# Two-layer pairwise embedding interaction network with a three-layer top MLP

A Trainium2 kernel in raw Bass, and a series of changes to it. Each change is traced through the code, then its result is given.

The kernel scores 512 samples in four tiles of 128. GpSimd gathers 26 embedding rows per sample, VectorE transposes them into `ex` and forms pair products in `prod`, and TensorE multiplies `prod` by the block-diagonal `bd` to get moments in `ps[0]` to `ps[3]`. Before and during tile 0, the interaction weights are folded on VectorE and transposed through `ps[4]` to `ps[7]`, and the dense inputs' share of the first top layer is put in `hd`. ScalarE evacuates the A moments into `TA` and `PTA`, VectorE the B moments into `TB` and `PTB`, and TensorE then runs the two interaction layers and the top layers. Every cross-engine order comes from explicit semaphores, and the counts of those used in every tile grow with the tile.

## The inputs

The reference program's inputs, by name, type and shape:

~~~text
dense_ctx: float32 [512, 16]
ids: int32 [512, 26]
tbl_0: float32 [125000, 32]
tbl_1: float32 [1250, 32]
tbl_2: float32 [12500, 32]
tbl_3: float32 [125000, 32]
tbl_4: float32 [125000, 32]
tbl_5: float32 [12500, 32]
tbl_6: float32 [12500, 32]
tbl_7: float32 [125000, 32]
tbl_8: float32 [12500, 32]
tbl_9: float32 [125000, 32]
tbl_10: float32 [12500, 32]
tbl_11: float32 [125000, 32]
tbl_12: float32 [125000, 32]
tbl_13: float32 [1250, 32]
tbl_14: float32 [1000, 32]
tbl_15: float32 [1250, 32]
tbl_16: float32 [12500, 32]
tbl_17: float32 [12500, 32]
tbl_18: float32 [1250, 32]
tbl_19: float32 [1250, 32]
tbl_20: float32 [1000, 32]
tbl_21: float32 [1000, 32]
tbl_22: float32 [1000, 32]
tbl_23: float32 [1250, 32]
tbl_24: float32 [1250, 32]
tbl_25: float32 [1250, 32]
W_top1: float32 [272, 512]
b_top1: float32 [512]
W_top2: float32 [512, 256]
b_top2: float32 [256]
W_top3: float32 [256, 1]
L0_rec_W1: float32 [128, 26, 26]
L0_rec_b1: float32 [128]
L0_rec_W2: float32 [128, 128, 26]
L0_rec_b2: float32 [128]
~~~

## The kernel

This version passes the check below.

~~~python
import concourse.bass as bass
from concourse import mybir
from contextlib import ExitStack
B, F, K, H = 512, 26, 32, 128
P = 128
TILES = B // P
Q = P // K
CH = P // Q
NA, NB = 14, 12
HA, HB = NA // 2, NB // 2
ONE = F
NF = F + 1
WA, WB = 3, 2
SA, SB = WA + 1, WB + 1
QA, QB = HA * SA, HB * SB + HB // 2
IA, IB = 2 * QA, 2 * QB
PA = IA + HA * HA
PBO = IB + 1 + HB * HB
RB = PBO + NB
CROSS = PA + PBO
PAIRS = CROSS + NB * NA
PK = 64
XA, XB = HA + WA, HB + WB
EB = 2 * XA
EW = EB + 2 * XB
COL_ONE, COL_B = NA, NA + 1
GB = NB // 2
D_IN, M1, M2 = 16, 512, 256
EG = 4
NE = CH // EG
PARTS = ((0, 8), (8, 24))
L1_AT = 2
BANK = 512
def pair_columns():
    half_a = [(x, (x + s - WA) % HA) for s in range(SA) for x in range(HA)]
    half_b = [(x, (x + s) % HB) for s in range(SB) for x in range(HB)] + [(x, x + SB) for x in range(HB // 2)]
    shifted = lambda pairs, f: [(x + f, y + f) for x, y in pairs]
    across = lambda f, n: [(f + x, f + n + y) for x in range(n) for y in range(n)]
    a = half_a + shifted(half_a, HA) + across(0, HA)
    b = shifted(half_b, NA) + shifted(half_b, NA + HB) + [(ONE, ONE)] + across(NA, HB)
    return a + b + [(a, NA + b) for b in range(NB) for a in range(NA)]
def build(nc, ids, tables, w1_xy, w1_yx, w2, b2, dense, wt1, bt1, wt2, bt2, wt3, ident_in, out):
    fp32, i32 = mybir.dt.float32, mybir.dt.int32
    ALU, ACT = mybir.AluOpType, mybir.ActivationFunctionType
    ctx = ExitStack()
    with ctx:
        def sb(name, shape, dt=fp32):
            return ctx.enter_context(nc.sbuf_tensor(name, shape, dt))
        def sem(name):
            return ctx.enter_context(nc.semaphore(name))
        idx = sb("idx", [P, TILES, F], i32)
        rows = sb("rows", [P, F, K])
        ex = sb("ex", [P, CH, EW])
        bd = sb("bd", [P, CH, Q, NF])
        prod = sb("prod", [P, CH, PA + RB])
        TA = sb("TA", [PA, 1 + NB, P])
        TB = sb("TB", [RB, NA + 1, P])
        PTA = sb("PTA", [PK + IA, HA, P])
        PTB = sb("PTB", [PK + IB + 1, HB, P])
        gram = sb("gram", [GB * NA, 2, P])
        w1a = sb("w1a", [H, PAIRS])
        w1b = sb("w1b", [H, PAIRS])
        w1s = sb("w1s", [H, PAIRS])
        w2s = sb("w2s", [H, F, H])
        Fw = sb("Fw", [H, F, CROSS])
        Fa = sb("Fa", [H, 2 * XA, NB, 2 * XA])
        Fb = sb("Fb", [H, 2 * XB, 2 * XB, NA])
        Fa1 = sb("Fa1", [H, XA, XA, HA])
        Fa2 = sb("Fa2", [H, XA, HA, XA])
        Fb1 = sb("Fb1", [H, XB, XB, HB])
        Fb2 = sb("Fb2", [H, XB, HB, XB])
        wA = sb("wA", [PA, NB, H])
        wB = sb("wB", [PBO, NA, H])
        wPA = sb("wPA", [PK + IA, HA, H])
        wPB = sb("wPB", [PK + IB + 1, HB, H])
        v1 = sb("v1", [P, 4, H])
        ident = sb("identity", [P, P])
        b2s = sb("b2s", [H, 1])
        b2k = sb("b2k", [H, 1])
        den = sb("den", [D_IN, B])
        t1 = sb("t1", [P, 3, M1])
        t2 = sb("t2", [P, M1 // P, M2])
        t3 = sb("t3", [P, M2 // P])
        c1 = sb("c1", [P, M1 // P])
        c2 = sb("c2", [P, M2 // P])
        Z = sb("Z", [P, 2, P])
        hd = sb("hd", [P, M1 // P, B])
        h1 = sb("h1", [P, M1 // P, P])
        h2 = sb("h2", [P, M2 // P, P])
        Y = sb("Y", [1, B])
        scrap = sb("scrap", [1, 1])
        ps = [ctx.enter_context(nc.psum_tensor(f"ps{i}", [P, BANK], fp32)) for i in range(8)]
        psA, psB = ps[0:2], ps[2:4]
        psZ = ps[5], ps[4]
        psH1, psH2 = ps[6:8]
        psY = psH2[0:1, M2:M2 + P]
        psV = ps[3]
        ids_in, pairs_in, ident_in_sb = sem("ids_in"), sem("pairs_in"), sem("identity_in")
        W2_CUTS = ((NA, NA + 4), (NA + 4, F), (0, NA // 2), (NA // 2, NA))
        w2_in = [sem(f"w2_part{n}_in") for n in range(len(W2_CUTS))]
        top_in = sem("top_in")
        a_rows, b_rows = sem("a_rows_gathered"), sem("b_rows_gathered")
        a_taken, b_taken = sem("a_rows_transposed"), sem("b_rows_transposed")
        b2_in, b2_ready = sem("b2_in"), sem("b2_ready")
        cleared, ones_set, gap_set = sem("cleared"), sem("ones_set"), sem("gaps_set")
        w1_sum, w1_ready = sem("w1_summed"), sem("w1_ready")
        f_done = sem("f_in_psum")
        f_kept = [sem("f_in_sbuf_by_act"), sem("f_in_sbuf_by_dve")]
        tr_done = sem("transposed_in_psum")
        tr_kept = [sem("transposed_in_sbuf_by_act"), sem("transposed_in_sbuf_by_dve")]
        v_done, v_kept = sem("z1_weights_in_psum"), sem("z1_weights_in_sbuf")
        a_wrapped, b_wrapped = sem("a_fields_repeated"), sem("b_fields_repeated")
        bd_a, bd_b = sem("a_fields_in_block_diagonal"), sem("b_fields_in_block_diagonal")
        a_prods, b_prods = sem("a_products_ready"), sem("b_products_ready")
        hd_done, hd_kept, h1_sum = sem("dense_part_in_psum"), sem("dense_part_in_sbuf"), sem("h1_summed")
        a_mom_done, b_mom_done = sem("a_moments_in_psum"), sem("b_moments_in_psum")
        a_mom_kept, b_mom_kept = sem("a_moments_in_sbuf"), sem("b_moments_in_sbuf")
        a1_a2_copies, fold_copies, fold_step = sem("a1_a2_copies"), sem("fold_copies"), sem("fold_step")
        inner_folded, w_folded = sem("inner_weights_folded"), sem("mixed_weights_folded")
        gram_in = sem("gram_in")
        z_done, z_kept = sem("z_in_psum"), sem("z_in_sbuf")
        h1_done, h1_kept = sem("h1_in_psum"), sem("h1_in_sbuf")
        h2_done, h2_kept = sem("h2_in_psum"), sem("h2_in_sbuf")
        y_done, y_kept = sem("y_in_psum"), sem("y_in_sbuf")
        out_done = sem("out_written")
        by_dve = [n % 2 == 1 and n < 14 for n in range(F)]
        taken = lambda n: sum(d == by_dve[n] for d in by_dve[:n + 1])
        f_order = list(range(NA, F)) + list(range(NA))
        def in_banks(slots):
            return [slots[i:i + 4] for i in range(0, len(slots), 4)]
        early = in_banks([("PB", j) for j in range(NA, F)]) + in_banks([("PA", j) for j in range(NA)])
        late = in_banks([("A", j) for j in range(NA, F)]) + in_banks([("B", j) for j in range(NA)])
        banks = early + late
        weights_by_dve = [n >= len(early) and (n - len(early)) % 2 == 1 for n in range(len(banks))]
        weights_taken = lambda n: sum(d == weights_by_dve[n] for d in weights_by_dve[:n + 1])
        block = ctx.enter_context(nc.Block())
        def view(tensor, start, steps):
            base = tensor[:]
            return bass.AP(base.tensor, base.offset + start, [list(base.ap[0])] + ([[s, n] for s, n in steps if n > 1] or [[1, 1]]))
        def diagonal(copy, q, first, width, lo, n, col):
            part = slice(q * K, (q + 1) * K)
            src = ex[part, :, first:first + 2 * width].rearrange("p c (u f) -> p c u f", u=2)[:, :, :, lo:lo + n]
            return copy(bd[part, :, q, col:col + 2 * n].rearrange("p c (u f) -> p c u f", u=2), src)
        def take_f(copy, n):
            j, bank = f_order[n], ps[n % 8]
            copy(Fw[:, j, :], bank[:, 0:CROSS])
            if j < NA:
                mixed = bank[:, CROSS:PAIRS].rearrange("h (b u a) -> h b u a", b=NB, u=2)
                to = Fa[:, j // HA * XA + WA + j % HA].rearrange("h b (u a) -> h b u a", u=2)
                copy(to[:, :, :, 0:WA], mixed[:, :, :, HA - WA:])
                return copy(to[:, :, :, WA:], mixed)
            j -= NA
            mixed = bank[:, CROSS:PAIRS].rearrange("h (u b a) -> h u b a", u=2, a=NA)
            to = Fb[:, j // HB * XB + j % HB].rearrange("h (u b) a -> h u b a", u=2)
            copy(to[:, :, HB:, :], mixed[:, :, 0:WB, :])
            return copy(to[:, :, 0:HB, :], mixed)
        def take_moments(copy, kind, k):
            def put(dst, rows, start, n, col):
                src = (psA if kind == "A" else psB)[k % 2][0:rows, 0:EG * Q * NF]
                return copy(dst[start:start + rows].rearrange("p j (q c) -> p c q j", q=Q)[:, k * EG:(k + 1) * EG],
                            src.rearrange("p (c q j) -> p c q j", c=EG, q=Q)[:, :, :, col:col + n])
            if kind == "A":
                put(TA, PA, 0, 1 + NB, COL_ONE)
                put(PTA, IA, 0, HA, 0)
                return put(PTA, IA, PK, HA, HA)
            put(TB, RB, 0, NA + 1, 0)
            put(PTB, IB + 1, 0, HB, COL_B)
            return put(PTB, IB + 1, PK, HB, COL_B + HB)
        def take_weights(copy, n):
            src = ps[4 + n % 4][:].rearrange("p (s h) -> p s h", h=H)
            runs = []
            for s, (kind, j) in enumerate(banks[n]):
                if kind == "A":
                    place = (wA, 0, PA, j - NA)
                elif kind == "B":
                    place = (wB, 0, PBO, j)
                elif kind == "PA":
                    place = (wPA, j // HA * PK, IA, j % HA)
                else:
                    place = (wPB, (j - NA) // HB * PK, IB + 1, (j - NA) % HB)
                if runs and runs[-1][1][:3] == place[:3]:
                    runs[-1][2] += 1
                else:
                    runs.append([s, place, 1])
            for s, (dst, start, rows, at), count in runs:
                i = copy(dst[start:start + rows, at:at + count, :], src[0:rows, s:s + count, :])
            return i
        @block.sync
        def _(sp):
            sp.dma_start(idx[:], ids.rearrange("(t p) f -> p t f", p=P)).then_inc(ids_in, 16)
            for n, (lo, hi) in enumerate(W2_CUTS):
                sp.dma_start(w2s[:, lo:hi, :], w2[:, lo:hi, :]).then_inc(w2_in[n], 16)
            sp.dma_start(t1[:, 0:2, :], wt1[0:2 * P, :].rearrange("(s p) n -> p s n", p=P)).then_inc(top_in, 16)
            sp.dma_start(t1[0:D_IN, 2, :], wt1[2 * P:2 * P + D_IN, :]).then_inc(top_in, 16)
            sp.dma_start(t2[:], wt2.rearrange("(s p) n -> p s n", p=P)).then_inc(top_in, 16)
            sp.dma_start(t3[:], wt3).then_inc(top_in, 16)
            sp.dma_start(c1[:], bt1).then_inc(top_in, 16)
            sp.dma_start(c2[:], bt2).then_inc(top_in, 16)
            sp.dma_start(den[:], dense).then_inc(top_in, 16)
            with sp.Fori(NE, NE * TILES + 1, NE) as count:
                sp.wait_ge(b_mom_kept, count)
                sp.wait_ge(z_kept, count)
                for b in range(NB):
                    sp.dma_start(gram[b % GB * NA:(b % GB + 1) * NA, b // GB, :],
                                 TB[PBO + b:PBO + b + 1, 0:NA, :]).then_inc(gram_in, 16)
            sp.wait_ge(y_kept, TILES)
            sp.dma_start(out, Y[:]).then_inc(out_done, 16)
            sp.wait_ge(out_done, 16)
        @block.gpsimd
        def _(pool):
            for t in (PTA, PTB):
                nc.gpsimd.memset(t[32:PK], 0.0).then_inc(gap_set, 1)
            pool.wait_ge(ids_in, 16)
            for t in range(TILES):
                for f in range(F):
                    if t > 0 and f == 0:
                        pool.wait_ge(a_taken, t)
                    if t > 0 and f == NA:
                        pool.wait_ge(b_taken, t)
                    nc.gpsimd.indirect_dma_start(
                        rows[:, f, :], None, tables[f],
                        bass.IndirectOffsetOnAxis(ap=idx[:, t, f:f + 1], axis=0),
                    ).then_inc(a_rows if f < NA else b_rows, 16)
        @block.vector
        def _(dve):
            nc.vector.memset(bd[:], 0.0).then_inc(cleared, 1)
            dve.wait_ge(pairs_in, 32)
            nc.vector.tensor_tensor(w1s[:], w1a[:], w1b[:], ALU.add).then_inc(w1_sum, 1)
            dve.wait_ge(w1_sum, 1)
            for c, step, n in ((WA * HA, QA, HA), (PA, QB, HB), (PA + IB, 1, 1)):
                for_both = [(step, 2), (1, n)] if n > 1 else [(1, 1)]
                nc.vector.tensor_copy(view(w1s, c, for_both), view(w1a, c, for_both)).then_inc(w1_ready, 1)
            nc.vector.memset(prod[:, :, PA + IB:PA + IB + 1], 1.0).then_inc(ones_set, 1)
            dve.wait_ge(cleared, 1)
            for q in range(Q):
                nc.vector.memset(bd[q * K:(q + 1) * K, :, q, COL_ONE:COL_ONE + 1], 1.0).then_inc(ones_set, 1)
            for t in (wPA, wPB):
                nc.vector.memset(t[32:PK], 0.0).then_inc(ones_set, 1)
            for n in range(F):
                if by_dve[n]:
                    dve.wait_ge(f_done, n + 1)
                    take_f(nc.vector.tensor_copy, n).then_inc(f_kept[1], 1)
            dve.wait_ge(b2_in, 16)
            nc.vector.tensor_scalar(b2k[:], b2s[:], float(K), None, ALU.mult).then_inc(b2_ready, 1)
            def circle(c0, chunks, col, e0, wrap, shifts, n):
                return nc.vector.tensor_tensor(
                    view(prod, c0 * (PA + RB) + col, [(PA + RB, chunks), (n, shifts), (1, n)]),
                    view(ex, c0 * EW + e0, [(EW, chunks), (0, shifts), (1, n)]),
                    view(ex, c0 * EW + e0 - wrap, [(EW, chunks), (1, shifts), (1, n)]), ALU.mult)
            def across(c0, chunks, col, e0, e1, n):
                return nc.vector.tensor_tensor(
                    view(prod, c0 * (PA + RB) + col, [(PA + RB, chunks), (n, n), (1, n)]),
                    view(ex, c0 * EW + e0, [(EW, chunks), (1, n), (0, n)]),
                    view(ex, c0 * EW + e1, [(EW, chunks), (0, n), (1, n)]), ALU.mult)
            def halves(lo, hi, width):
                first = 0 if width == XA else EB
                return ex[:, :, first:first + 2 * width].rearrange("p c (u f) -> p c u f", u=2)[:, :, :, lo:hi]
            def arrive_a(t):
                dve.wait_ge(a_rows, 16 * NA * t + 16 * NA)
                for u in range(2):
                    i = nc.vector.transpose(ex[:, :, u * XA + WA:(u + 1) * XA].rearrange("p c f -> p f c"),
                                            rows[:, u * HA:(u + 1) * HA, :])
                i.then_inc(a_taken, 1)
            def part_a(t, used):
                dve.wait_ge(a_taken, t + 1)
                nc.vector.tensor_copy(halves(0, WA, XA), halves(HA, XA, XA)).then_inc(a_wrapped, 1)
                if used is not None:
                    dve.wait_ge(b_mom_done, used)
                for q in range(Q):
                    diagonal(nc.vector.tensor_copy, q, 0, XA, WA, HA, 0).then_inc(bd_a, 1)
                across(0, CH, IA, WA, XA + WA, HA)
                dve.wait_ge(a_wrapped, t + 1)
                for u in range(2):
                    i = circle(0, CH, u * QA, u * XA + WA, WA, SA, HA)
                i.then_inc(a_prods, 1)
            def part_b(t):
                dve.wait_ge(b_rows, 16 * NB * t + 16 * NB)
                for u in range(2):
                    i = nc.vector.transpose(ex[:, :, EB + u * XB:EB + u * XB + HB].rearrange("p c f -> p f c"),
                                            rows[:, NA + u * HB:NA + (u + 1) * HB, :])
                i.then_inc(b_taken, 1)
                dve.wait_ge(b_taken, t + 1)
                nc.vector.tensor_copy(halves(HB, XB, XB), halves(0, WB, XB)).then_inc(b_wrapped, 1)
                dve.wait_ge(b_wrapped, t + 1)
                for c0, chunks in PARTS:
                    c = slice(c0, c0 + chunks)
                    nc.vector.tensor_copy(prod[:, c, PA + PBO:PA + RB].rearrange("p c (u f) -> p c u f", u=2),
                                          halves(0, HB, XB)[:, c])
                    across(c0, chunks, PA + IB + 1, EB, EB + XB, HB)
                    for u in range(2):
                        e0, col = EB + u * XB, PA + u * QB
                        circle(c0, chunks, col, e0, 0, SB, HB)
                        i = nc.vector.tensor_tensor(
                            prod[:, c0:c0 + chunks, col + SB * HB:col + QB], ex[:, c0:c0 + chunks, e0:e0 + SB],
                            ex[:, c0:c0 + chunks, e0 + SB:e0 + HB], ALU.mult)
                    i.then_inc(b_prods, 1)
                dve.wait_ge(bd_a, Q * t + Q)
                dve.wait_ge(bd_b, Q * t + Q)
                dve.wait_ge(a_prods, t + 1)
                dve.wait_ge(b_prods, len(PARTS) * t + len(PARTS))
            def first_layer(t):
                dve.wait_ge(h1_done, t + 1)
                nc.vector.tensor_tensor(h1[:], psH1[:].rearrange("p (m n) -> p m n", n=P),
                                        hd[:, :, bass.ds(t * P, P)], ALU.add).then_inc(h1_sum, 1)
                dve.wait_ge(h1_sum, t + 1)
                nc.vector.tensor_scalar(h1[:], h1[:], 0.0, None, ALU.max).then_inc(h1_kept, 1)
            def add(to, steps, source, start, source_steps):
                dst = view(Fw, to, steps)
                return nc.vector.tensor_tensor(dst, dst, view(source, start, source_steps), ALU.add)
            def fold_a(base, n_j, source, start, sj, sx, sy, second):
                full = SA - second
                at, shift = (WA * sx, sy) if not second else (WA * sy, sx)
                return add(base, [(CROSS, n_j), (HA, full), (1, HA)],
                           source, start + at, [(sj, n_j), (shift, full), (sx + sy, HA)])
            def fold_b(base, n_j, source, start, sj, sx, sy, second):
                shift = sy if second else sx
                add(base + second * HB, [(CROSS, n_j), (HB, SB - second), (1, HB)],
                    source, start + second * shift, [(sj, n_j), (shift, SB - second), (sx + sy, HB)])
                return add(base + SB * HB, [(CROSS, n_j), (1, HB // 2)],
                           source, start + SB * shift, [(sj, n_j), (sx + sy, HB // 2)])
            by_half = lambda t, n: t[:].rearrange("h (u j) b a -> h u j (b a)", u=2)
            AJ, BJ = NB * 2 * XA, 2 * XB * NA
            def fold_inside_b(second):
                fold_b((NA + HB) * CROSS + PA, HB, Fb1, 0, 1, XB * HB, HB, second)
                return fold_b(NA * CROSS + PA + QB, HB, Fb2, 0, XB, HB * XB, 1, second)
            def fold_inside_a(second):
                fold_a(HA * CROSS, HA, Fa1, 0, 1, XA * HA, HA, second)
                return fold_a(QA, HA, Fa2, 0, XA, HA * XA, 1, second)
            def fold_mixed_a(second):
                for u in range(2):
                    fold_a(NA * CROSS + u * QA, NB, Fa, u * XA * (AJ + 1), 2 * XA, AJ, 1, second)
                first, other = ((1, HA), (AJ, HA)) if second else ((AJ, HA), (1, HA))
                return add(NA * CROSS + IA, [(CROSS, NB), (HA, HA), (1, HA)], Fa,
                           (XA + WA) * AJ + WA if second else WA * AJ + XA + WA, [(2 * XA, NB), first, other])
            def fold_mixed_b(second):
                for u in range(2):
                    fold_b(PA + u * QB, NA, Fb, u * XB * (BJ + NA), 1, BJ, NA, second)
                first, other = ((NA, HB), (BJ, HB)) if second else ((BJ, HB), (NA, HB))
                return add(PA + IB + 1, [(CROSS, NA), (HB, HB), (1, HB)], Fb,
                           XB * BJ if second else XB * NA, [(1, NA), first, other])
            dve.wait_ge(f_kept[0], sum(not d for d in by_dve[:NB]))
            dve.wait_ge(f_kept[1], sum(by_dve[:NB]))
            nc.vector.tensor_copy(by_half(Fb, XB)[:, :, HB:XB], by_half(Fb, XB)[:, :, 0:WB])
            b_across = Fw[:, NA:F, PA + IB + 1:CROSS]
            for u, to in enumerate((Fb1, Fb2)):
                src = b_across[:, u * HB:(u + 1) * HB].rearrange("h j (x y) -> h j x y", y=HB)
                nc.vector.tensor_copy(to[:, 0:HB, 0:HB, 0:HB], src)
                if u == 0:
                    nc.vector.tensor_copy(to[:, 0:HB, HB:XB, :], src[:, :, 0:WB, :])
                else:
                    nc.vector.tensor_copy(to[:, 0:HB, :, HB:XB], src[:, :, :, 0:WB])
                i = nc.vector.tensor_copy(to[:, HB:XB, 0:HB, 0:HB], src[:, 0:WB])
            i.then_inc(fold_copies, 1)
            dve.wait_ge(fold_copies, 1)
            fold_inside_b(0).then_inc(fold_step, 1)
            dve.wait_ge(fold_step, 1)
            fold_inside_b(1).then_inc(inner_folded, 1)
            arrive_a(0)
            part_a(0, None)
            dve.wait_ge(f_kept[0], F - sum(by_dve))
            dve.wait_ge(f_kept[1], sum(by_dve))
            nc.vector.tensor_copy(by_half(Fa, XA)[:, :, 0:WA], by_half(Fa, XA)[:, :, HA:XA]).then_inc(fold_copies, 1)
            fold_mixed_b(0)
            dve.wait_ge(a1_a2_copies, 1)
            fold_inside_a(0).then_inc(fold_step, 1)
            dve.wait_ge(fold_copies, 2)
            dve.wait_ge(fold_step, 2)
            fold_inside_a(1).then_inc(inner_folded, 1)
            fold_mixed_a(0).then_inc(fold_step, 1)
            def take_b_moments(k, count):
                dve.wait_ge(b_mom_done, count)
                take_moments(nc.vector.tensor_copy, "B", k).then_inc(b_mom_kept, 1)
            part_b(0)
            dve.wait_ge(fold_step, 3)
            for k in range(NE):
                take_b_moments(k, k + 1)
                if k == 0:
                    fold_mixed_a(1)
                if k == 1:
                    fold_mixed_b(1).then_inc(w_folded, 1)
            arrive_a(1)
            for n in range(len(banks)):
                if weights_by_dve[n]:
                    dve.wait_ge(tr_done, n + 1)
                    take_weights(nc.vector.tensor_copy, n).then_inc(tr_kept[1], 1)
            part_a(1, NE)
            part_b(1)
            for k in range(NE):
                take_b_moments(k, NE + k + 1)
                if k == L1_AT + 1:
                    first_layer(0)
            with dve.Fori(2, TILES) as t:
                arrive_a(t)
                part_a(t, NE * t)
                part_b(t)
                for k in range(NE):
                    take_b_moments(k, NE * t + (k + 1))
                    if k == L1_AT + 1:
                        first_layer(t - 1)
            first_layer(TILES - 1)
        @block.scalar
        def _(act):
            act.dma_start(w1a[:], w1_xy).then_inc(pairs_in, 16)
            act.dma_start(w1b[:], w1_yx).then_inc(pairs_in, 16)
            act.dma_start(ident[:], ident_in).then_inc(ident_in_sb, 16)
            act.dma_start(b2s[:], b2).then_inc(b2_in, 16)
            for n in range(F):
                if not by_dve[n]:
                    act.wait_ge(f_done, n + 1)
                    take_f(nc.scalar.copy, n).then_inc(f_kept[0], 1)
            act.wait_ge(f_kept[1], sum(by_dve))
            act.wait_ge(f_kept[0], F - sum(by_dve))
            for u, to in enumerate((Fa1, Fa2)):
                src = Fw[:, u * HA:(u + 1) * HA, IA:PA].rearrange("h j (x y) -> h j x y", y=HA)
                main = to[:, :, WA:, :] if u == 0 else to[:, :, :, WA:]
                nc.scalar.copy(main[:, WA:], src)
                if u == 0:
                    nc.scalar.copy(to[:, WA:, 0:WA, :], src[:, :, HA - WA:, :])
                else:
                    nc.scalar.copy(to[:, WA:, :, 0:WA], src[:, :, :, HA - WA:])
                i = nc.scalar.copy(main[:, 0:WA], src[:, HA - WA:])
            i.then_inc(a1_a2_copies, 1)
            act.wait_ge(v_done, 1)
            for s, n in enumerate((PA, PBO, GB * NA, GB * NA)):
                i = nc.scalar.copy(v1[0:n, s, :], psV[0:n, s * H:(s + 1) * H])
            i.then_inc(v_kept, 1)
            def take_a_moments(k, count):
                act.wait_ge(a_mom_done, count)
                take_moments(nc.scalar.copy, "A", k).then_inc(a_mom_kept, 1)
            def take_z(s, count):
                act.wait_ge(z_done, count)
                nc.scalar.activation(Z[:, s, :], psZ[s][:, 0:P], ACT.Identity,
                                     bias=b2k[:] if s else 0.0).then_inc(z_kept, NE // 2)
            def take_h2(t):
                act.wait_ge(h2_done, t + 1)
                for m in range(M2 // P):
                    i = nc.scalar.activation(h2[:, m, :], psH2[:, m * P:(m + 1) * P], ACT.Relu, bias=c2[:, m:m + 1])
                i.then_inc(h2_kept, 1)
            def take_y(t):
                act.wait_ge(y_done, t + 1)
                nc.scalar.copy(Y[:, bass.ds(t * P, P)], psY).then_inc(y_kept, 1)
            def take_weights_of(group):
                for n in group:
                    if not weights_by_dve[n]:
                        act.wait_ge(tr_done, n + 1)
                        take_weights(nc.scalar.copy, n).then_inc(tr_kept[0], 1)
            def diagonal_b(t):
                act.wait_ge(b_taken, t + 1)
                for q in range(Q):
                    diagonal(nc.scalar.copy, q, EB, XB, 0, HB, COL_B).then_inc(bd_b, 1)
            act.wait_ge(ones_set, 1 + Q + 2)
            take_weights_of(range(len(early)))
            act.wait_ge(top_in, 7 * 16)
            for m in range(M1 // P):
                act.wait_ge(hd_done, m + 1)
                nc.scalar.activation(hd[:, m, :], ps[4 + m][:], ACT.Identity, bias=c1[:, m:m + 1]).then_inc(hd_kept, 1)
            act.wait_ge(gap_set, 2)
            act.wait_ge(cleared, 1)
            act.wait_ge(v_kept, 1)
            nc.scalar.copy(scrap[:], v1[0:1, 0, 0:1]).then_inc(z_kept, NE)
            diagonal_b(0)
            for k in range(NE):
                take_a_moments(k, k + 1)
            take_weights_of(range(len(early), len(banks)))
            act.wait_ge(b2_ready, 1)
            take_z(1, 1)
            take_z(0, 2)
            with act.Fori(0, TILES - 1) as t:
                diagonal_b(t + 1)
                for k in range(NE):
                    take_a_moments(k, NE * t + (NE + k + 1))
                take_h2(t)
                take_z(1, 2 * t + 3)
                take_y(t)
                take_z(0, 2 * t + 4)
            take_h2(TILES - 1)
            take_y(TILES - 1)
        @block.tensor
        def _(pe):
            pe.wait_ge(w1_ready, 3)
            for n, j in enumerate(f_order):
                for m, (lo, hi) in enumerate(W2_CUTS):
                    if j == lo:
                        pe.wait_ge(w2_in[m], 16)
                if n >= 8:
                    pe.wait_ge(f_kept[by_dve[n - 8]], taken(n - 8))
                nc.tensor.matmul(ps[n % 8][:, 0:PAIRS], w2s[:, j, :], w1s[:],
                                 start=True, stop=True).then_inc(f_done, 1)
            pe.wait_ge(ident_in_sb, 16)
            pe.wait_ge(f_kept[0], F - sum(by_dve))
            pe.wait_ge(f_kept[1], sum(by_dve))
            for s, (c, n) in enumerate(((0, PA), (PA, PBO), (CROSS, GB * NA), (CROSS + GB * NA, GB * NA))):
                i = nc.tensor.transpose(psV[0:n, s * H:(s + 1) * H], w1s[:, c:c + n], ident[:])
            i.then_inc(v_done, 1)
            def moments(k, tile, reuse):
                if k == 0:
                    pe.wait_ge(bd_a, Q * tile + Q)
                    pe.wait_ge(bd_b, Q * tile + Q)
                    pe.wait_ge(a_prods, tile + 1)
                for n, (c0, _) in enumerate(PARTS):
                    if k * EG == c0:
                        pe.wait_ge(b_prods, len(PARTS) * tile + (n + 1))
                for bank, col, n, done, kept in ((psA[k % 2], 0, PA, a_mom_done, a_mom_kept),
                                                 (psB[k % 2], PA, RB, b_mom_done, b_mom_kept)):
                    if reuse is not None:
                        pe.wait_ge(kept, reuse)
                    for e in range(EG):
                        c = k * EG + e
                        i = nc.tensor.matmul(bank[0:n, e * Q * NF:(e + 1) * Q * NF], prod[:, c, col:col + n],
                                             bd[:, c, :, :], start=True, stop=True)
                    i.then_inc(done, 1)
            def z2_layer(t):
                pe.wait_ge(a_mom_kept, NE * t + NE)
                pe.wait_ge(b_mom_kept, NE * t + NE)
                pe.wait_ge(z_kept, NE * t + NE)
                terms = ([(wA[:, j, :], TA[:, 1 + j, :]) for j in range(NB)] +
                         [(wB[:, j, :], TB[0:PBO, j, :]) for j in range(NA)] +
                         [(wPA[:, j, :], PTA[:, j, :]) for j in range(HA)] +
                         [(wPB[:, j, :], PTB[:, j, :]) for j in range(HB)])
                for n, (w, x) in enumerate(terms):
                    i = nc.tensor.matmul(psZ[1][:, 0:P], w, x, start=(n == 0), stop=(n == len(terms) - 1))
                i.then_inc(z_done, 1)
            def z1_layer(t):
                nc.tensor.matmul(psZ[0][:, 0:P], v1[0:PA, 0, :], TA[:, 0, :], start=True, stop=False)
                nc.tensor.matmul(psZ[0][:, 0:P], v1[0:PBO, 1, :], TB[0:PBO, NA, :], start=False, stop=False)
                pe.wait_ge(gram_in, 16 * NB * t + 16 * NB)
                for s in range(2):
                    i = nc.tensor.matmul(psZ[0][:, 0:P], v1[0:GB * NA, 2 + s, :], gram[:, s, :],
                                         start=False, stop=(s == 1))
                i.then_inc(z_done, 1)
            def layer1(t):
                pe.wait_ge(z_kept, NE * t + 2 * NE)
                for m in range(M1 // P):
                    o, cols = psH1[:, m * P:(m + 1) * P], slice(m * P, (m + 1) * P)
                    nc.tensor.matmul(o, t1[:, 1, cols], Z[:, 1, :], start=True, stop=False)
                    i = nc.tensor.matmul(o, t1[:, 0, cols], Z[:, 0, :], start=False, stop=True)
                i.then_inc(h1_done, 1)
            def layer2(t):
                pe.wait_ge(h1_kept, t + 1)
                for m in range(M2 // P):
                    for s in range(M1 // P):
                        i = nc.tensor.matmul(psH2[:, m * P:(m + 1) * P], t2[:, s, m * P:(m + 1) * P], h1[:, s, :],
                                             start=(s == 0), stop=(s == M1 // P - 1))
                i.then_inc(h2_done, 1)
            def layer3(t):
                pe.wait_ge(h2_kept, t + 1)
                for s in range(M2 // P):
                    i = nc.tensor.matmul(psY, t3[:, s:s + 1], h2[:, s, :], start=(s == 0), stop=(s == M2 // P - 1))
                i.then_inc(y_done, 1)
            def transpose_weights(group):
                for n in group:
                    if n >= 4:
                        pe.wait_ge(tr_kept[weights_by_dve[n - 4]], weights_taken(n - 4))
                    for s, (kind, j) in enumerate(banks[n]):
                        c, m = {"A": (0, PA), "B": (PA, PBO), "PA": (0, IA), "PB": (PA, IB + 1)}[kind]
                        i = nc.tensor.transpose(ps[4 + n % 4][0:m, s * H:(s + 1) * H], Fw[:, j, c:c + m], ident[:])
                    i.then_inc(tr_done, 1)
            in_b = len(in_banks(range(NB)))
            pe.wait_ge(inner_folded, 1)
            transpose_weights(range(in_b))
            pe.wait_ge(inner_folded, 2)
            transpose_weights(range(in_b, len(early)))
            pe.wait_ge(tr_kept[0], len(early))
            pe.wait_ge(top_in, 7 * 16)
            for m in range(M1 // P):
                nc.tensor.matmul(ps[4 + m][:], t1[0:D_IN, 2, m * P:(m + 1) * P], den[:],
                                 start=True, stop=True).then_inc(hd_done, 1)
            pe.wait_ge(v_kept, 1)
            pe.wait_ge(ones_set, 1 + Q + 2)
            for k in range(NE):
                moments(k, 0, k - 1 if k >= 2 else None)
            pe.wait_ge(w_folded, 1)
            pe.wait_ge(hd_kept, M1 // P)
            transpose_weights(range(len(early), len(banks)))
            for kept, by in ((tr_kept[0], False), (tr_kept[1], True)):
                pe.wait_ge(kept, sum(d == by for d in weights_by_dve))
            z2_layer(0)
            z1_layer(0)
            with pe.Fori(0, TILES - 1) as t:
                for k in range(NE):
                    moments(k, t + 1, NE * t + (NE + max(0, k - 1)))
                    if k == L1_AT:
                        layer1(t)
                layer2(t)
                z2_layer(t + 1)
                layer3(t)
                z1_layer(t + 1)
            layer1(TILES - 1)
            layer2(TILES - 1)
            layer3(TILES - 1)
def kernel(**inputs):
    import numpy as np
    import concourse.bacc as bacc
    from concourse.bass_utils import run_bass_kernel_spmd
    a = {k: np.asarray(v) for k, v in inputs.items()}
    w1, b1 = a["L0_rec_W1"], a["L0_rec_b1"]
    padded = np.zeros((H, NF, NF), w1.dtype)
    padded[:, :F, :F] = w1
    padded[:, F, F] = b1
    x, y = np.array(pair_columns()).T
    arrays = {
        "ids": np.ascontiguousarray(a["ids"]),
        "w1_xy": np.ascontiguousarray(padded[:, x, y]),
        "w1_yx": np.ascontiguousarray(padded[:, y, x]),
        "w2": np.ascontiguousarray(a["L0_rec_W2"].transpose(1, 2, 0)),
        "b2": np.ascontiguousarray(a["L0_rec_b2"].reshape(H, 1)),
        "dense": np.ascontiguousarray(a["dense_ctx"].T),
        "wt1": np.ascontiguousarray(a["W_top1"]),
        "bt1": np.ascontiguousarray(a["b_top1"].reshape(M1 // P, P).T),
        "wt2": np.ascontiguousarray(a["W_top2"]),
        "bt2": np.ascontiguousarray(a["b_top2"].reshape(M2 // P, P).T),
        "wt3": np.ascontiguousarray(a["W_top3"].reshape(M2 // P, P).T),
        "ident": np.eye(P, dtype=np.float32),
    }
    for f in range(F):
        arrays[f"tbl_{f}"] = np.ascontiguousarray(a[f"tbl_{f}"])
    nc = bacc.Bacc("TRN2", target_bir_lowering=False, num_devices=1)
    ap = {n: nc.dram_tensor(n, v.shape, mybir.dt.from_np(v.dtype), kind="ExternalInput").ap() for n, v in arrays.items()}
    out = nc.dram_tensor("y", (1, B), mybir.dt.float32, kind="ExternalOutput").ap()
    build(nc, ap["ids"], [ap[f"tbl_{f}"] for f in range(F)], ap["w1_xy"], ap["w1_yx"], ap["w2"], ap["b2"],
          ap["dense"], ap["wt1"], ap["bt1"], ap["wt2"], ap["bt2"], ap["wt3"], ap["ident"], out)
    r = run_bass_kernel_spmd(nc, [arrays], core_ids=[0])
    return r.results[0]["y"].reshape(B, 1)
~~~

## The check

Each version is built for the chip and then run in the instruction-level simulator with its race detector on. The run must end, and the outputs must be finite and agree with the reference within bounds. A version can fail by a data race (a PSUM bank conflict among them), a semaphore race, a deadlock, NaN or inf, wrong values, a read of memory that it has not written, or a refusal by the build. The simulator fills memory that was never written with NaN and refuses most reads of bytes that still belong to an earlier tile.

## Change 1, to the kernel above

~~~diff
--- before.py
+++ after.py
@@ -282,6 +282,8 @@
                 dve.wait_ge(b_taken, t + 1)
                 nc.vector.tensor_copy(halves(HB, XB, XB), halves(0, WB, XB)).then_inc(b_wrapped, 1)
                 dve.wait_ge(b_wrapped, t + 1)
+                for q in range(Q):
+                    diagonal(nc.vector.tensor_copy, q, EB, XB, 0, HB, COL_B).then_inc(bd_b, 1)
                 for c0, chunks in PARTS:
                     c = slice(c0, c0 + chunks)
                     nc.vector.tensor_copy(prod[:, c, PA + PBO:PA + RB].rearrange("p c (u f) -> p c u f", u=2),
@@ -372,6 +374,7 @@
                 take_moments(nc.vector.tensor_copy, "B", k).then_inc(b_mom_kept, 1)
             part_b(0)
             dve.wait_ge(fold_step, 3)
+            dve.wait_ge(gap_set, 2)
             for k in range(NE):
                 take_b_moments(k, k + 1)
                 if k == 0:
@@ -424,6 +427,10 @@
             for s, n in enumerate((PA, PBO, GB * NA, GB * NA)):
                 i = nc.scalar.copy(v1[0:n, s, :], psV[0:n, s * H:(s + 1) * H])
             i.then_inc(v_kept, 1)
+            act.wait_ge(top_in, 7 * 16)
+            for m in range(M1 // P):
+                act.wait_ge(hd_done, m + 1)
+                nc.scalar.activation(hd[:, m, :], ps[4 + m][:], ACT.Identity, bias=c1[:, m:m + 1]).then_inc(hd_kept, 1)
             def take_a_moments(k, count):
                 act.wait_ge(a_mom_done, count)
                 take_moments(nc.scalar.copy, "A", k).then_inc(a_mom_kept, 1)
@@ -444,21 +451,12 @@
                     if not weights_by_dve[n]:
                         act.wait_ge(tr_done, n + 1)
                         take_weights(nc.scalar.copy, n).then_inc(tr_kept[0], 1)
-            def diagonal_b(t):
-                act.wait_ge(b_taken, t + 1)
-                for q in range(Q):
-                    diagonal(nc.scalar.copy, q, EB, XB, 0, HB, COL_B).then_inc(bd_b, 1)
             act.wait_ge(ones_set, 1 + Q + 2)
             take_weights_of(range(len(early)))
-            act.wait_ge(top_in, 7 * 16)
-            for m in range(M1 // P):
-                act.wait_ge(hd_done, m + 1)
-                nc.scalar.activation(hd[:, m, :], ps[4 + m][:], ACT.Identity, bias=c1[:, m:m + 1]).then_inc(hd_kept, 1)
             act.wait_ge(gap_set, 2)
             act.wait_ge(cleared, 1)
             act.wait_ge(v_kept, 1)
             nc.scalar.copy(scrap[:], v1[0:1, 0, 0:1]).then_inc(z_kept, NE)
-            diagonal_b(0)
             for k in range(NE):
                 take_a_moments(k, k + 1)
             take_weights_of(range(len(early), len(banks)))
@@ -466,7 +464,6 @@
             take_z(1, 1)
             take_z(0, 2)
             with act.Fori(0, TILES - 1) as t:
-                diagonal_b(t + 1)
                 for k in range(NE):
                     take_a_moments(k, NE * t + (NE + k + 1))
                 take_h2(t)
@@ -492,6 +489,10 @@
             for s, (c, n) in enumerate(((0, PA), (PA, PBO), (CROSS, GB * NA), (CROSS + GB * NA, GB * NA))):
                 i = nc.tensor.transpose(psV[0:n, s * H:(s + 1) * H], w1s[:, c:c + n], ident[:])
             i.then_inc(v_done, 1)
+            pe.wait_ge(top_in, 7 * 16)
+            for m in range(M1 // P):
+                nc.tensor.matmul(ps[4 + m][:], t1[0:D_IN, 2, m * P:(m + 1) * P], den[:],
+                                 start=True, stop=True).then_inc(hd_done, 1)
             def moments(k, tile, reuse):
                 if k == 0:
                     pe.wait_ge(bd_a, Q * tile + Q)
@@ -549,7 +550,9 @@
                 i.then_inc(y_done, 1)
             def transpose_weights(group):
                 for n in group:
-                    if n >= 4:
+                    if n < 4:
+                        pe.wait_ge(hd_kept, n + 1)
+                    else:
                         pe.wait_ge(tr_kept[weights_by_dve[n - 4]], weights_taken(n - 4))
                     for s, (kind, j) in enumerate(banks[n]):
                         c, m = {"A": (0, PA), "B": (PA, PBO), "PA": (0, IA), "PB": (PA, IB + 1)}[kind]
@@ -560,17 +563,11 @@
             transpose_weights(range(in_b))
             pe.wait_ge(inner_folded, 2)
             transpose_weights(range(in_b, len(early)))
-            pe.wait_ge(tr_kept[0], len(early))
-            pe.wait_ge(top_in, 7 * 16)
-            for m in range(M1 // P):
-                nc.tensor.matmul(ps[4 + m][:], t1[0:D_IN, 2, m * P:(m + 1) * P], den[:],
-                                 start=True, stop=True).then_inc(hd_done, 1)
             pe.wait_ge(v_kept, 1)
             pe.wait_ge(ones_set, 1 + Q + 2)
             for k in range(NE):
                 moments(k, 0, k - 1 if k >= 2 else None)
             pe.wait_ge(w_folded, 1)
-            pe.wait_ge(hd_kept, M1 // P)
             transpose_weights(range(len(early), len(banks)))
             for kept, by in ((tr_kept[0], False), (tr_kept[1], True)):
                 pe.wait_ge(kept, sum(d == by for d in weights_by_dve))
~~~

The change moves the block-diagonal copies of the B fields from ScalarE to VectorE inside `part_b`, adds a `gap_set` wait on VectorE, and runs the dense matmuls and their evacuation before the weight transposes. Two things are to be checked: whether each `bd` B-column write follows the matmuls reading the previous tile, and whether ScalarE reads each dense result in `ps[4 + m]` before `transpose_weights` overwrites it.

`part_a(t, used)` holds VectorE at `dve.wait_ge(b_mom_done, used)`, with `used` 8 for tile 1 and `NE * t` in the loop. `moments` adds one to `b_mom_done` per `k`, on the last B matmul, after that `k`'s A matmuls. Matmuls complete in program order (the Trainium skill, "TensorE: Matmul & The Clock Gate"), so 8t means that every earlier tile's read of `bd` is over. `part_b(t)` follows on the same queue, and tile 0 has only the memset behind `cleared`. `bd_b` still gains 4 per tile against `Q * t + Q`.

The dense matmuls follow waits for 19 and 7 in `f_kept`, so `ps[4]` to `ps[7]` are free. ScalarE reads `ps[4 + m]` and posts `hd_kept`. Bank n below 4 writes `ps[4 + n]` after `pe.wait_ge(hd_kept, n + 1)`, so each read precedes the overwrite. ScalarE needs only `v_done`, `top_in` and `hd_done` there, which closes no circle.

GpSimd zeroes `PTB` rows 32 to 63 and VectorE writes rows 0 to 42; `dve.wait_ge(gap_set, 2)` orders them.

Verdict: it passes the check.

Result: the version passed the check.

## Change 2, on top of change 1

~~~diff
--- before.py
+++ after.py
@@ -374,7 +374,6 @@
                 take_moments(nc.vector.tensor_copy, "B", k).then_inc(b_mom_kept, 1)
             part_b(0)
             dve.wait_ge(fold_step, 3)
-            dve.wait_ge(gap_set, 2)
             for k in range(NE):
                 take_b_moments(k, k + 1)
                 if k == 0:
~~~

The change removes VectorE's `gap_set` wait, which stood before the first `take_b_moments` calls. Two things are to be checked: whether some remaining chain of waits orders GpSimd's memset of `PTB[32:PK]` before the first VectorE write to those rows, and whether both gap memsets are complete before `z2_layer(0)` reads `PTA` and `PTB`.

GpSimd's memset covers `PTB` rows 32 to 63, and `put(PTB, IB + 1, 0, HB, COL_B)` writes rows 0 to 42, so rows 32 to 42 are shared. Before the copies in `take_b_moments(0, 1)` VectorE has waited on its own counts such as `bd_b` and `fold_step`, on DMA and gather counts, on `f_done`, on ScalarE's `f_kept[0]` and `a1_a2_copies`, and on `b_mom_done`. The gathers are issued after the memsets, but a Pool instruction's completion does not hold back the next one (the Trainium skill, "GPSIMD Engine Reference"). For `b_mom_done`, TensorE needs DMA counts, VectorE's counts and ScalarE's `f_kept[0]`, `v_kept`, `hd_kept` and `tr_kept[0]`. The ScalarE counts named so far are all posted above `act.wait_ge(gap_set, 2)`. `a_mom_kept`, posted below it, is awaited only from `k` = 2. No chain orders the memset before the write at `k` = 0.

`z2_layer(0)` waits for 8 in `a_mom_kept`, which ScalarE posts after `gap_set` reached 2. Both memsets are therefore complete before that read, yet this says nothing of memset against moment. The first VectorE write to `PTB` races with the memset, and a late memset would zero moments in rows 32 to 42.

Verdict: it fails with a data race.

Result: the version failed with a data race.

~~~text
RaceCondition: Single-core race (core 0)
WRITE(PTB) without proper synchronization with prior op WRITE(PTB) which is Pool instruction #6, but this WRITE is only synchronized with Pool instructions through #4.
Prior Instruction I-91 :  PL Memset out=[dt.float32@PTB_set+24576:[[768, 32], [1, 768]]] mode=Const constant=0  update:S[gaps_set]++1
Current Instruction I-537 : DVE TensorCopy out=[dt.float32@PTB_set:[[768, 43], [1, 4], [32, 4], [128, 6]]] in=[dt.float32@ps2_set+15:[[512, 43], [27, 16], [1, 6]]] 
~~~

## Change 3, to the kernel above

~~~diff
--- before.py
+++ after.py
@@ -282,6 +282,8 @@
                 dve.wait_ge(b_taken, t + 1)
                 nc.vector.tensor_copy(halves(HB, XB, XB), halves(0, WB, XB)).then_inc(b_wrapped, 1)
                 dve.wait_ge(b_wrapped, t + 1)
+                for q in range(Q):
+                    diagonal(nc.vector.tensor_copy, q, EB, XB, 0, HB, COL_B).then_inc(bd_b, 1)
                 for c0, chunks in PARTS:
                     c = slice(c0, c0 + chunks)
                     nc.vector.tensor_copy(prod[:, c, PA + PBO:PA + RB].rearrange("p c (u f) -> p c u f", u=2),
~~~

The change adds the block-diagonal copies of the B fields to `part_b` on VectorE, each incrementing `bd_b`, while ScalarE's `diagonal_b` stays. Two things are to be checked: whether the VectorE and ScalarE writes to the same `bd` columns are ordered against each other, and whether `bd_b` reaching `Q * tile + Q` still means that all the tile's B copies are in place before `moments` reads `bd`.

VectorE's new copies in `part_b` and ScalarE's `diagonal_b` both write `bd` columns 15 to 26 from the same `ex` columns. Both follow `b_taken` reaching `t + 1`, and neither engine waits for the other's copies. `bd_b` is one shared counter, and the two writers are unordered against each other.

Each tile now adds 8 to `bd_b`, while `moments` still waits for `Q * tile + Q`, which is 4 for tile 0. VectorE's four copies meet that alone. TensorE can then read chunk 0 of `bd` with `diagonal_b(0)` still outstanding, because ScalarE must first evacuate the four dense banks. ScalarE's last wait on TensorE there is `hd_done`, posted by matmuls issued before `moments`, so nothing orders its write to `bd` after TensorE's read.

The late ScalarE write is thus unordered both against VectorE's copies and against TensorE's read that follows them, and either conflict is a data race on `bd`. The copied values are equal; the missing order is what the check refuses.

Verdict: it fails with a data race.

Result: the version failed with a data race.

~~~text
RaceCondition: Single-core race (core 0)
WRITE(bd) without proper synchronization with prior op READ(bd) which is PE instruction #65, but this WRITE is only synchronized with PE instructions through #60.
Prior Instruction I-1160 :  PE Matmult out=[dt.float32@ps2_set:[[512, 91], [1, 108]]] in=[dt.float32@bd_set:[[3456, 128], [1, 108]], dt.float32@prod_set+105:[[6272, 128], [1, 91]]] start_tensor_calc=True stop_tensor_calc=True tile_size=(128, 128) tile_position=(0, 0) 
Current Instruction I-914 : ACT TensorCopy wait:S[b_rows_transposed]>=1 out=[dt.float32@bd_set+15:[[3456, 32], [108, 32], [1, 12]]] in=[dt.float32@ex_set+20:[[1152, 32], [36, 32], [8, 2], [1, 6]]]  update:S[b_fields_in_block_diagonal]++1
~~~
